# A change to a kernel

A Trainium2 kernel in raw Bass. Each change is traced through the code before it is run; then its result is given, and at the end why.

## The inputs

From the reference program:

~~~python
kernel_name = 'mk_metaformer_d1_conv_nchw128_r4_4e395d'
_drawn_inputs = setup_inputs
def setup_inputs(seed: int=0):
    np.random.seed(seed)
    _w = jnp.asarray
    def _rec_inputs():
        import jax
        import jax.numpy as jnp
        _gk = jax.random.key(seed)
        x = -7.109e-05 + 0.9999 * jax.random.normal(jax.random.fold_in(_gk, 1), (8, 32, 64, 64), jnp.float32)
        return x
    x = _rec_inputs()
    def _L0_conv_setup():
        import jax, jax.numpy as jnp
        import numpy as np
        HEADS = 4
        WS = 8
        EPS = 1e-06
        key = jax.random.key(seed)
        k1, k2, k3 = jax.random.split(key, 3)
        B, C, H, W = (8, 32, 64, 64)
        x = jax.random.normal(k1, (B, C, H, W), dtype=jnp.float32)
        norm_w = jnp.ones((C,), dtype=jnp.float32)
        norm_b = jnp.zeros((C,), dtype=jnp.float32)
        qkv_w = jax.random.normal(k2, (3 * C, C), dtype=jnp.float32) * C ** (-0.5)
        qkv_b = jnp.zeros((3 * C,), dtype=jnp.float32)
        proj_w = jax.random.normal(k3, (C, C), dtype=jnp.float32) * C ** (-0.5)
        proj_b = jnp.zeros((C,), dtype=jnp.float32)
        return {'x': x, 'norm_w': norm_w, 'norm_b': norm_b, 'qkv_w': qkv_w, 'qkv_b': qkv_b, 'proj_w': proj_w, 'proj_b': proj_b}
    _L0_conv_all = _L0_conv_setup()
    _L0_conv_in = {k: v for k, v in _L0_conv_all.items() if k in ('norm_w', 'norm_b', 'qkv_w', 'qkv_b', 'proj_w', 'proj_b')}
    del _L0_conv_all
    def _L0_ffn_setup():
        import jax, jax.numpy as jnp
        import numpy as np
        B, N, D, C, E, K = (8, 2048, 32, 32, 8, 2)
        key = jax.random.key(seed)
        k0, k1, k2 = jax.random.split(key, 3)
        x = jax.random.normal(k0, (B, N, D), dtype=jnp.float32)
        router_w = jax.random.normal(k1, (D, E), dtype=jnp.float32) * 0.05
        router_b = jnp.zeros((E,), dtype=jnp.float32)
        expert_w = jax.random.normal(k2, (E, D, C), dtype=jnp.float32) * (1.0 / np.sqrt(D))
        expert_b = jnp.zeros((E, C), dtype=jnp.float32)
        return {'x': x, 'router_w': router_w, 'router_b': router_b, 'expert_w': expert_w, 'expert_b': expert_b}
    _L0_ffn_all = _L0_ffn_setup()
    _L0_ffn_in = {k: v for k, v in _L0_ffn_all.items() if k in ('router_w', 'router_b', 'expert_w', 'expert_b')}
    del _L0_ffn_all
    return {'x': x, 'L0_conv_norm_w': _L0_conv_in['norm_w'], 'L0_conv_norm_b': _L0_conv_in['norm_b'], 'L0_conv_qkv_w': _L0_conv_in['qkv_w'], 'L0_conv_qkv_b': _L0_conv_in['qkv_b'], 'L0_conv_proj_w': _L0_conv_in['proj_w'], 'L0_conv_proj_b': _L0_conv_in['proj_b'], 'L0_ffn_router_w': _L0_ffn_in['router_w'], 'L0_ffn_router_b': _L0_ffn_in['router_b'], 'L0_ffn_expert_w': _L0_ffn_in['expert_w'], 'L0_ffn_expert_b': _L0_ffn_in['expert_b']}
def setup_inputs(seed=0):
    import zlib
    import numpy as np
    out = dict(_drawn_inputs(seed))
    spreads = {'L0_conv_norm_w': (1.0, 0.2),
     'L0_conv_norm_b': (0.0, 0.1),
     'L0_conv_qkv_b': (0.0, 0.1),
     'L0_conv_proj_b': (0.0, 0.1),
     'L0_ffn_router_b': (0.0, 0.1),
     'L0_ffn_expert_b': (0.0, 0.1)}
    factors = {}
    for name, (base, spread) in spreads.items():
        noise = np.random.default_rng([zlib.crc32(name.encode()), seed]).standard_normal(out[name].shape)
        drawn = base * np.exp(spread * noise) if base else spread * noise
        out[name] = jnp.asarray(drawn.astype(out[name].dtype))
    for name, factor in factors.items():
        out[name] = (out[name] * factor).astype(out[name].dtype)
    return out
~~~

## The kernel

This version passes the check below. Parts that the changes do not touch are left out, as marked.

~~~python
from contextlib import ExitStack
import concourse.bass as bass
from concourse import mybir
B, C, H, W = 8, 32, 64, 64
HEADS, WS, E = 4, 8, 8
D = C // HEADS
TOK = WS * WS
NW = W // WS
P = 128
IMG = P // C
GROUPS = B // IMG
CHUNK = WS * W
BANDS = H // WS
CHUNKS = GROUPS * BANDS
QUAD = 4
QUADS = CHUNKS // QUAD
PAIRS = IMG // 2
HALVES = HEADS // 2
SPLITS = 3
SCALE = float(D) ** -0.5
EPS_CONV, EPS_FFN, EPS_INST = 1e-6, 1e-5, 1e-6
WEIGHTS = (("c_centre", (P,)), ("c_mean", (C,)), ("c_spread", (QUAD, P)), ("c_eps", (3,)),
# ... lines 23 to 26 left out
FAR = -3.0e38
F32 = mybir.dt.float32
BF16 = mybir.dt.bfloat16
ALU = mybir.AluOpType
ACT = mybir.ActivationFunctionType
AX = mybir.AxisListType
def metaformer_block(nc, io):
    x_v = io["x"].rearrange("(g b) c y x -> g (b c) (y x)", b=IMG)
    out_v = io["out"].rearrange("(g b) c (n y) x -> (b c) g n (y x)", b=IMG, y=WS)
    with ExitStack() as ctx:
        def sb(name, shape, dt=F32):
            return ctx.enter_context(nc.sbuf_tensor(name, shape, dt))
        def sem(name):
            return ctx.enter_context(nc.semaphore(name))
# ... lines 41 to 47 left out
        t_norm = x_win
# ... lines 49 to 53 left out
        v_flat = v_cols[:].rearrange("p u g b n d -> p (u g b n d)")
# ... lines 55 to 65 left out
        k_sb = sb("k_sb", [P, CHUNK])
        neg_max = sb("neg_max", [P, 4, PAIRS * HEADS])
        gate_f32 = sb("gate_f32", [P, QUADS * CHUNK])
        g_work = sb("g_work", [P, 2, CHUNK])
        g_diff, g_exp = g_work[:, 0, :], g_work[:, 1, :]
        probs = late[:, :].rearrange("p (s n) -> p s n", s=4)
        o_tok = sb("o_tok", [P, 2, 16, 32])
        o_rden = sb("o_rden", [P, 2, 32])
        o_norm = sb("o_norm", [P, 2, 8, 32])
        o_chan = sb("o_chan", [P, CHUNK])
        gate_parts = sb("gate_parts", [P, SPLITS, CHUNK], BF16)
        gate_rows = sb("gate_rows", [P, QUADS * QUAD * CHUNK], BF16)
        def g3(k):
            return v_flat[:, k * CHUNK:(k + 1) * CHUNK].rearrange("p (g e) -> p g e", e=E)
        logit, logit_t, g_a, g_b, g_mask1, g_mask2, g_rest, gate_t = (
            v_flat[:, k * CHUNK:(k + 1) * CHUNK] for k in range(8))
        small = sb("small", [P, 6, CHUNK // E])
        weights = sb("weights_sb", [P, io["weights"].shape[1]])
        const, at = {}, 0
        for n, dims in WEIGHTS:
# ... lines 86 to 96 left out
        bank = [ctx.enter_context(nc.psum_tensor(f"bank{i}", [P, 512], F32)) for i in range(8)]
# ... lines 98 to 103 left out
        def norm_sems(tag):
            return {n: sem(f"{tag}_{n}") for n in
                    ("centred_ps", "squared", "var_ps", "std_ready", "rstd_ready", "rstd_ps", "normed")}
        ln1, ln2 = norm_sems("ln1"), norm_sems("ln2")
# ... lines 108 to 133 left out
        x2_done = sem("x2_done")
        logits_ps = sem("logits_ps")
        gate_step = sem("gate_step")
        gate_diff = sem("gate_diff")
        gate_part = sem("gate_part")
        gate_exp = sem("gate_exp")
        gates_in = sem("gates_in")
        x_rep_in = [sem(f"x_rep_in{u}") for u in range(2)]
# ... lines 142 to 144 left out
        summed = sem("summed")
        stored = sem("stored")
        out_free = sem("out_free")
        XC, NORMED, X2, SH, EXP, OT, SC, Y, SUM, OUT, ONE = 2, 2, 3, 2, 2, 2, 2, 2, 2, 2, 1
        GATE_OPS = 20
        block = ctx.enter_context(nc.Block())
        @block.sync
        def _(sp):
            per = BANDS // QUAD
            for q in range(QUADS):
                sp.dma_start(stage[:, q * QUAD * CHUNK:(q + 1) * QUAD * CHUNK],
                             x_v[q // per, :, (q % per) * QUAD * CHUNK:(q % per + 1) * QUAD * CHUNK]
                             ).then_inc(x_loaded[q], 16)
            def move_gates(ats):
                for j, at in enumerate(ats):
                    for s in range(SPLITS):
                        sp.dma_start(gate_rows[32 * s:32 * s + 32, bass.ds(at, CHUNK)],
                                     gate_parts[32 * j:32 * j + 32, s, :]).then_inc(gates_in, 16)
            def repeat_tokens(at, pair):
                for b in range(IMG):
                    for e in range(IMG):
                        sp.dma_start(x_rep[32 * e:32 * e + 32, pair, b, :, :].rearrange("p j n -> p (j n)"),
                                     t_norm[32 * b:32 * b + 32, bass.ds(at, 2 * CHUNK)]).then_inc(x_rep_in[pair], 16)
            sp.wait_ge(ln2["normed"], QUAD + NORMED)
            first = [j * CHUNK for j in range(QUAD)]
            repeat_tokens(first[0], 0)
            sp.wait_ge(gate_step, GATE_OPS + ONE)
            move_gates(first)
            repeat_tokens(first[2], 1)
            with sp.Fori(0, QUADS - 1) as q:
                used0 = sp.snap(q * QUAD + (2 + SUM))
                split, used1 = sp.snap(q * GATE_OPS + (2 * GATE_OPS + ONE)), sp.snap(q * QUAD + (4 + SUM))
                ats = [sp.snap(q * (QUAD * CHUNK) + (QUAD + j) * CHUNK) for j in range(QUAD)]
                sp.wait_ge(summed, used0)
                repeat_tokens(ats[0], 0)
                sp.wait_ge(gate_step, split)
                move_gates(ats)
                sp.wait_ge(summed, used1)
                repeat_tokens(ats[2], 1)
        @block.gpsimd
        def _(pool):
            pool.sem_inc(out_free, OUT)
            pool.memset(v_flat, 0.0).then_inc(filled, 1)
            pool.memset(gate_rows[:, :], 0.0).then_inc(filled, 1)
            pool.wait_ge(filled, 2)
            for b in range(2):
                pool.memset(v_cols[b * 64:b * 64 + 64, :, :, b, 1, :].rearrange("p u g d -> p (u g) d"),
                            1.0).then_inc(filled, 1)
                pool.wait_ge(filled, 3 + b)
            for q in range(QUADS):
                pool.wait_ge(x_loaded[q], 16)
                with pool.Fori(q * QUAD, (q + 1) * QUAD) as c:
                    pool.tensor_copy(
                        x_win[:, bass.ds(c * CHUNK, CHUNK)].rearrange("p (win y x) -> p win y x", win=NW, y=WS),
                        stage[:, bass.ds(c * CHUNK, CHUNK)].rearrange("p (y win x) -> p win y x", win=NW, y=WS),
                    ).then_inc(x_win_ready, 1)
            with pool.Fori(0, QUADS // 2) as i:
                for u in range(2):
                    for j in range(QUAD):
                        c = i * (2 * QUAD) + (u * QUAD + j)
                        pool.wait_ge(summed, c + 1 + SUM)
                        pool.dma_start(out_v[:, bass.ds(i, 1), u * QUAD + j, :].rearrange("p a n -> p (a n)"),
                                       out_sb[:, j % 2, :]).then_inc(stored, 16)
                        pool.wait_ge(stored, c * 16 + 16)
                        pool.sem_inc(out_free, 1)
        def centre(pe, sems, quad, j, source):
            c = quad * QUAD + j
            pe.wait_ge(sems["squared"], c + 1)
            nc.tensor.matmul(bank[j % 2][:, :], const["c_centre"][:, :], source(c),
                             start=True, stop=True).then_inc(sems["centred_ps"], 1)
        def variances(pe, sems, quad):
            pe.wait_ge(sems["std_ready"], quad + ONE)
            pe.wait_ge(sems["squared"], quad * QUAD + (QUAD + XC))
            for j in range(QUAD):
                last = nc.tensor.matmul(bank[2][32 * j:32 * j + 32, :], const["c_mean"][:, :], squares[:, j, :],
                                        start=True, stop=True)
            last.then_inc(sems["var_ps"], 1)
        def spread(pe, sems, quad, j, banks):
            c = quad * QUAD + j
            if j == 0:
                pe.wait_ge(sems["rstd_ready"], quad + (1 + ONE))
            pe.wait_ge(sems["normed"], c + (1 + NORMED - len(banks)))
            nc.tensor.matmul(bank[banks[j % len(banks)]][:, :], const["c_spread"][:, j, :], rstd[:, :],
                             start=True, stop=True).then_inc(sems["rstd_ps"], 1)
        def square(act, sems, quad, j, target):
            c = quad * QUAD + j
            act.wait_ge(sems["centred_ps"], c + 1)
            nc.scalar.activation(target[:, bass.ds(c * CHUNK, CHUNK)], bank[j % 2][:, :], ACT.Copy)
            if j == 0:
                act.wait_ge(sems["var_ps"], quad + ONE)
            nc.scalar.activation(squares[:, j, :], bank[j % 2][:, :], ACT.Square).then_inc(sems["squared"], 1)
        def deviations(act, sems, quad, eps):
            act.wait_ge(sems["var_ps"], quad + (1 + ONE))
            act.wait_ge(sems["rstd_ready"], quad + ONE)
            nc.scalar.activation(std[:, :], bank[2][:, :], ACT.Sqrt, bias=eps).then_inc(sems["std_ready"], 1)
        def reciprocals(dve, sems, quad):
            dve.wait_ge(sems["std_ready"], quad + (1 + ONE))
            dve.wait_ge(sems["rstd_ps"], quad * QUAD + ONE)
            nc.vector.reciprocal(rstd[:, :], std[:, :]).then_inc(sems["rstd_ready"], 1)
        def normalise(dve, sems, quad, j, target, banks):
            c = quad * QUAD + j
            at = bass.ds(c * CHUNK, CHUNK)
            dve.wait_ge(sems["rstd_ps"], c + (1 + ONE))
            nc.vector.tensor_tensor(target[:, at], target[:, at], bank[banks[j % len(banks)]][:, :],
                                    ALU.mult).then_inc(sems["normed"], 1)
        LN1_BANKS, LN2_BANKS = (3, 4), (3,)
        @block.tensor
        def _(pe):
            for s, k in ((proj_ps, ONE), (ln1["var_ps"], ONE), (ln2["var_ps"], ONE),
# ... lines 254 to 256 left out
            def natural(c):
                return stage[:, bass.ds(c * CHUNK, CHUNK)].rearrange("p (y win x) -> p win y x", win=NW, y=WS)
# ... lines 259 to 263 left out
            nc.tensor.matmul(bank[7][:, 0:1], const["c_wp"][:, :], const["c_vb"][:, :],
                             start=True, stop=True).then_inc(bias_ps, 1)
            variances(pe, ln1, 0)
            for q in range(1, QUADS):
# ... lines 268 to 275 left out
            def queries(m):
                pe.wait_ge(x_cur_ready, m + 1)
                pe.wait_ge(x2_done, m + 1)
                nc.tensor.matmul(bank[0][:, :], const["c_wq"][:, :], x_cur[:, :],
                                 start=True, stop=True).then_inc(q_ps, 1)
            def keys(m):
                pe.wait_ge(q_done, m + 1)
                nc.tensor.matmul(bank[0][:, :], const["c_wk"][:, :], x_cur[:, :],
                                 start=True, stop=True).then_inc(k_ps, 1)
            def values(m):
                pe.wait_ge(v_done, m * 2)
                for w in range(NW):
                    for hl in range(2):
                        last = nc.tensor.matmul(bank[1][64 * hl:64 * hl + 64, w * 64:w * 64 + 64],
                                                x_cur[:, w * TOK:w * TOK + TOK], const["c_wv"][:, hl, :],
                                                start=True, stop=True)
                last.then_inc(v_ps, 1)
# ... lines 293 to 302 left out
            def turn(n, w):
                pe.wait_ge(shifted_done, n * NW + (w + 1 + SH))
                pe.wait_ge(exp_done, n * NW + (w + 1))
                for k in range(PAIRS * HALVES):
                    last = nc.tensor.transpose(bank[4 + w % 2][:, k * P:k * P + P],
                                               shifted[:, w % 4, k * P:k * P + P], const["c_ident"][:, :])
                last.then_inc(turned_ps, 1)
# ... lines 310 to 324 left out
            def project(n, k_waits):
                pe.wait_ge(o_back, n * 2 + 2)
                pe.wait_ge(k_done, k_waits)
                nc.tensor.matmul(bank[0][:, :], const["c_wp"][:, :], o_chan[:, :],
                                 start=True, stop=True).then_inc(proj_ps, 1)
            def chunk(m, u, first=False, final=False):
                for w in range(NW):
                    score(m, u, w)
                    if not final:
                        if w == 1:
                            queries(m + 1)
                        if w == 2:
                            keys(m + 1)
                    if w >= 2:
                        turn(m, w - 2)
                    elif not first:
                        turn(m - 1, w - 2 + NW)
                    if w >= 3:
                        weigh(m, u, w - 3)
                    elif not first:
                        weigh(m - 1, 1 - u, w - 3 + NW)
                    if w == 4 and not final:
                        values(m + 1)
                    if w == 6 and not first:
                        project(m - 1, CHUNKS if final else m + 2)
# ... lines 350 to 364 left out
            pe.wait_ge(x2_done, CHUNKS + X2)
            def tokens(c):
                return act_all[:, bass.ds(c * CHUNK, CHUNK)]
            def router(quad):
                pe.wait_ge(ln2["normed"], quad * QUAD + (QUAD + NORMED))
                pe.wait_ge(ln2["std_ready"], quad + (1 + ONE))
                for j in range(QUAD):
                    last = nc.tensor.matmul(bank[2][:, :], const["c_router"][:, j, :],
                                            t_norm[:, bass.ds((quad * QUAD + j) * CHUNK, CHUNK)],
                                            start=(j == 0), stop=(j == QUAD - 1))
                last.then_inc(logits_ps, 1)
            def spread_gates(quad, j, k):
                at = (quad * QUAD + j) * CHUNK
                pe.wait_ge(scaled_done, (quad * QUAD + j) * 8 + (k + 1))
                nc.tensor.matmul(bank[4 + k % 2][:, :], gate_sel[:, k * P:(k + 1) * P], gate_rows[:, bass.ds(at, CHUNK)],
                                 start=True, stop=True).then_inc(gate_ps, 1)
            def expert(quad, j, k):
                b, eh = k // 2, k % 2
                pe.wait_ge(scaled_done, (quad * QUAD + j) * 8 + (k + 1 + SC))
                nc.tensor.matmul(bank[6 + j % 2][32 * b:32 * b + 32, :], const["c_we"][:, eh, :],
                                 scaled[:, k % 2, :], start=False, stop=(eh == 1),
                                 skip_group_check=True).then_inc(y_step, 1)
            def mixture(quad, last=False):
                pe.wait_ge(gates_in, quad * (QUAD * SPLITS * 16) + QUAD * SPLITS * 16)
                for j in range(QUAD):
                    c = quad * QUAD + j
                    pe.wait_ge(summed, c + 1)
                    nc.tensor.matmul(bank[6 + j % 2][:, :], const["c_eb"][:, j, :],
                                     gate_f32[:, bass.ds(quad * CHUNK, CHUNK)],
                                     start=True, stop=False, skip_group_check=True)
                    for k in range(2 * IMG + 1):
                        if k < 2 * IMG:
                            spread_gates(quad, j, k)
                        if k >= 1:
                            expert(quad, j, k - 1)
                        if last:
                            continue
                        if j == 0 and k < QUAD:
                            centre(pe, ln2, quad + 1, k, tokens)
                        if j == 0 and k == 6:
                            variances(pe, ln2, quad + 1)
                        if j == 1 and 1 <= k <= QUAD:
                            spread(pe, ln2, quad + 1, k - 1, LN2_BANKS)
                    if j == 1 and not last:
                        router(quad + 1)
            for j in range(QUAD):
                centre(pe, ln2, 0, j, tokens)
            variances(pe, ln2, 0)
            for j in range(QUAD):
                spread(pe, ln2, 0, j, LN2_BANKS)
            router(0)
            with pe.Fori(0, QUADS - 1) as q:
                mixture(q)
            mixture(QUADS - 1, last=True)
        @block.scalar
        def _(act):
            for sems in (ln1, ln2):
                act.sem_inc(sems["squared"], XC)
                act.sem_inc(sems["std_ready"], ONE)
# ... lines 424 to 438 left out
            def current(m):
                nc.scalar.activation(x_cur[:, :], act_all[:, bass.ds(m * CHUNK, CHUNK)], ACT.Identity,
                                     bias=inst_t[:, bass.ds(m, 1)], scale=inst_s[:, bass.ds(m, 1)]
                                     ).then_inc(x_cur_ready, 1)
            def copy_queries(m):
                act.wait_ge(q_ps, m + 1)
                act.wait_ge(q_masks, m)
                nc.scalar.activation(q_sb[:, :], bank[0][:, :], ACT.Identity, bias=qb_scaled[:, 0:1],
                                     scale=SCALE).then_inc(q_done, 1)
            def copy_keys(m):
                act.wait_ge(k_ps, m + 1)
                act.wait_ge(k_masks, m)
                nc.scalar.activation(k_sb[:, :], bank[0][:, :], ACT.Identity,
                                     bias=const["c_kb"][:, 0:1]).then_inc(k_done, 1)
            def mask_keys(m, u, h):
                if h == 0:
                    act.wait_ge(k_done, m + 1)
                one = nc.scalar.activation(k_head[:, u, h, :], k_sb[:, :], ACT.Copy,
                                           scale=const["c_masks"][:, IMG + h:IMG + h + 1])
                if h == HEADS - 1:
                    one.then_inc(k_masks, 1)
            def copy_values(m, u):
                act.wait_ge(v_ps, m + 1)
                for hl in range(2):
                    nc.scalar.activation(v_cols[64 * hl:64 * hl + 64, u, :, hl, 0, :],
                                         bank[1][64 * hl:64 * hl + 64, :].rearrange("p (g d) -> p g d", d=D),
                                         ACT.Copy).then_inc(v_done, 1)
            def exps(n, w):
                act.wait_ge(turned_ps, n * NW + (w + 1))
                nc.scalar.activation(probs[:, w % 4, :], bank[4 + w % 2][:, :], ACT.Exp).then_inc(exp_done, 1)
            def chunk(m, u, first=False, final=False):
                for w in range(NW):
                    if w >= 2:
                        exps(m, w - 2)
                    elif not first:
                        exps(m - 1, w - 2 + NW)
                    if not final:
                        if w == 0:
                            current(m + 1)
                        if w == 1:
                            copy_queries(m + 1)
                        if w == 2:
                            copy_keys(m + 1)
                        if 3 <= w < 3 + HEADS:
                            mask_keys(m + 1, 1 - u, w - 3)
                        if w == 5:
                            copy_values(m + 1, 1 - u)
# ... lines 486 to 498 left out
            chunk(CHUNKS - 1, 1, final=True)
            exps(CHUNKS - 1, NW - 2)
            exps(CHUNKS - 1, NW - 1)
            def prepare(quad):
                for j in range(QUAD):
                    square(act, ln2, quad, j, t_norm)
                deviations(act, ln2, quad, const["c_eps"][:, 1:2])
                act.wait_ge(gate_diff, quad + 1)
                nc.scalar.activation(g_exp, g_diff, ACT.Exp).then_inc(gate_exp, 1)
            prepare(0)
            with act.Fori(0, QUADS - 1) as q:
                prepare(q + 1)
        @block.vector
        def _(dve):
            for s, k in ((ln1["normed"], NORMED), (ln2["normed"], NORMED), (x2_done, X2), (o_turned, OT),
# ... lines 514 to 521 left out
            nc.vector.tensor_tensor(proj_bias[:, :], bank[7][:, 0:1], const["c_pb"][:, :],
                                    ALU.add).then_inc(biases_ready, 1)
            def statistics(quad):
                for j in range(QUAD):
                    c = quad * QUAD + j
                    dve.wait_ge(ln1["normed"], c + (1 + NORMED))
                    nc.vector.bn_stats(stats[:, bass.ds(c, 1), :].rearrange("p a s -> p (a s)"),
                                       act_all[:, bass.ds(c * CHUNK, CHUNK)]).then_inc(stats_done, 1)
            reciprocals(dve, ln1, 0)
            with dve.Fori(0, QUADS - 1) as q:
# ... lines 532 to 556 left out
            def mask_queries(m, u, b):
                dve.wait_ge(q_done, m + 1)
                one = nc.vector.tensor_scalar(q_img[:, u, :, b, :], q_sb[:, :].rearrange("p (win t) -> p win t", win=NW),
                                              const["c_masks"][:, b:b + 1], None, ALU.mult)
                if b == IMG - 1:
                    one.then_inc(q_masks, 1)
# ... lines 563 to 589 left out
            def residual(n):
                dve.wait_ge(proj_ps, n + 1 + ONE)
                at = bass.ds(n * CHUNK, CHUNK)
                nc.vector.scalar_tensor_tensor(out=act_all[:, at], in0=bank[0][:, :], scalar=proj_bias[:, 0:1],
                                               in1=x_win[:, at], op0=ALU.add, op1=ALU.add).then_inc(x2_done, 1)
            def chunk(m, u, first=False, final=False):
                for w in range(NW):
                    shift(m, w)
                    if 3 <= w < 3 + IMG and not final:
                        mask_queries(m + 1, 1 - u, w - 3)
                    if w == 3 and not first:
                        outputs(m - 1, 1)
                    if w == NW - 1:
                        if not first:
                            residual(m - 1)
                        outputs(m, 0)
# ... lines 606 to 614 left out
            residual(CHUNKS - 1)
            def wide(k):
                return small[:, k, :].unsqueeze(2).to_broadcast([P, CHUNK // E, E])
            def g(t):
                return t.rearrange("p (g e) -> p g e", e=E)
            def gates(quad, first=False):
                steps = [0]
                def link(ins):
                    steps[0] += 1
                    ins.then_inc(gate_step, 1)
                    dve.wait_ge(gate_step, quad * GATE_OPS + (steps[0] + ONE))
                v = nc.vector
                rank8 = const["c_rank"][:, :].unsqueeze(1).to_broadcast([P, CHUNK // E, E])
                dve.wait_ge(logits_ps, quad + 1)
                link(v.tensor_scalar(logit, bank[2][:, :], const["c_rb"][:, 0:1], None, ALU.add))
                link(v.transpose(logit_t, logit))
                link(v.tensor_reduce(small[:, 0, :], g(logit_t), AX.X, ALU.max))
                link(v.tensor_tensor(g(g_a), g(logit_t), wide(0), ALU.is_equal))
                link(v.tensor_tensor(g(g_b), g(g_a), rank8, ALU.mult))
                link(v.tensor_reduce(small[:, 1, :], g(g_b), AX.X, ALU.max))
                link(v.tensor_tensor(g(g_mask1), g(g_b), wide(1), ALU.is_equal))
                link(v.scalar_tensor_tensor(out=g_rest, in0=g_mask1, scalar=FAR, in1=logit_t,
                                            op0=ALU.mult, op1=ALU.add))
                link(v.tensor_reduce(small[:, 2, :], g(g_rest), AX.X, ALU.max))
                link(v.tensor_tensor(g(g_a), g(g_rest), wide(2), ALU.is_equal))
                link(v.tensor_tensor(g(g_b), g(g_a), rank8, ALU.mult))
                link(v.tensor_reduce(small[:, 3, :], g(g_b), AX.X, ALU.max))
                link(v.tensor_tensor(g(g_mask2), g(g_b), wide(3), ALU.is_equal))
                v.tensor_tensor(g(g_diff), g(logit_t), wide(0), ALU.subtract).then_inc(gate_diff, 1)
                link(v.tensor_tensor(g_a, g_mask1, g_mask2, ALU.add))
                dve.wait_ge(gate_exp, quad + 1)
                link(v.tensor_tensor(g_b, g_exp, g_a, ALU.mult))
                link(v.tensor_reduce(small[:, 4, :], g(g_b), AX.X, ALU.add))
                link(v.reciprocal(small[:, 5, :], small[:, 4, :]))
                link(v.tensor_tensor(g(gate_t), g(g_b), wide(5), ALU.mult))
                f32 = g_rest
                link(v.transpose(f32, gate_t))
                if not first:
                    dve.wait_ge(gates_in, quad * (QUAD * SPLITS * 16))
                v.tensor_copy(gate_parts[:, 0, :], f32).then_inc(gate_part, 1)
                v.tensor_copy(gate_f32[:, bass.ds(quad * CHUNK, CHUNK)], f32)
                dve.wait_ge(gate_part, quad * 3 + 1)
                v.tensor_tensor(g_a, f32, gate_parts[:, 0, :], ALU.subtract).then_inc(gate_part, 1)
                dve.wait_ge(gate_part, quad * 3 + 2)
                v.tensor_copy(gate_parts[:, 1, :], g_a).then_inc(gate_part, 1)
                dve.wait_ge(gate_part, quad * 3 + 3)
                link(v.tensor_tensor(gate_parts[:, 2, :], g_a, gate_parts[:, 1, :], ALU.subtract))
                assert steps[0] == GATE_OPS, steps
            def mixture(quad, last=False):
                for j in range(QUAD):
                    c = quad * QUAD + j
                    if j % 2 == 0:
                        dve.wait_ge(x_rep_in[j // 2], quad * (IMG * IMG * 16) + IMG * IMG * 16)
                    for k in range(2 * IMG):
                        dve.wait_ge(gate_ps, c * 8 + (k + 1))
                        dve.wait_ge(y_step, c * 8 + (k + 1))
                        nc.vector.tensor_tensor(scaled[:, k % 2, :], x_rep[:, j // 2, k // 2, j % 2, :],
                                                bank[4 + k % 2][:, :], ALU.mult).then_inc(scaled_done, 1)
                        if last:
                            continue
                        if j == 1 and 2 <= k < 2 + QUAD:
                            normalise(dve, ln2, quad + 1, k - 2, t_norm, LN2_BANKS)
                        if j == 2 and k == 1:
                            gates(quad + 1)
                    dve.wait_ge(y_step, c * 8 + (8 + Y))
                    dve.wait_ge(out_free, c + 1)
                    nc.vector.tensor_tensor(
                        out_sb[:, j % 2, :].rearrange("p (y win x) -> p win y x", win=NW, y=WS),
                        bank[6 + j % 2][:, :].rearrange("p (win y x) -> p win y x", win=NW, y=WS),
                        act_all[:, bass.ds(c * CHUNK, CHUNK)].rearrange("p (win y x) -> p win y x", win=NW, y=WS),
                        ALU.add).then_inc(summed, 1)
                    if j == 0 and not last:
                        reciprocals(dve, ln2, quad + 1)
            reciprocals(dve, ln2, 0)
            for j in range(QUAD):
                normalise(dve, ln2, 0, j, t_norm, LN2_BANKS)
            gates(0, first=True)
            with dve.Fori(0, QUADS - 1) as q:
                mixture(q)
            mixture(QUADS - 1, last=True)
def _layout(i):
    import numpy as np
    f = np.float32
    eye = np.eye(IMG, dtype=f)
    w = {k[len("L0_"):]: np.asarray(v) for k, v in i.items() if k != "x"}
    qkv = w["conv_qkv_w"].reshape(3, C, C)
    qkv_b = w["conv_qkv_b"].reshape(3, C)
    def per_image(block):
        out = np.zeros((IMG, block.shape[0], IMG, block.shape[1]), f)
        for b in range(IMG):
            out[b, :, b, :] = block
        return out.reshape(IMG * block.shape[0], IMG * block.shape[1])
    def column(v):
        return np.tile(v, IMG).reshape(P, 1)
    wv = np.zeros((IMG, C, 2, IMG, HALVES, D), f)
    for b in range(IMG):
        wv[b, :, :, b] = qkv[2].T.reshape(C, HALVES, 2, D).transpose(0, 2, 1, 3)
    eb = np.zeros((QUAD, IMG, E, QUAD, IMG, C), f)
    for j in range(QUAD):
        for b in range(IMG):
            eb[j, b, :, j, b, :] = w["ffn_expert_b"]
    spread = np.zeros((QUAD, IMG, E, QUAD, IMG, C), f)
    router = np.zeros((IMG, C, QUAD, QUAD, IMG, E), f)
    for b in range(IMG):
        for j in range(QUAD):
            router[b, :, j, j, b, :] = w["ffn_router_w"]
    gate = np.zeros((QUAD, IMG, E, IMG, 2, IMG, C), f)
    for b in range(IMG):
        for j in range(QUAD):
            spread[j, b, 0, j, b, :] = 1
        for e in range(E):
            gate[:SPLITS, b, e, b, e // 4, e % 4, :] = 1
    masks = np.zeros((IMG, HEADS, D, IMG + HEADS), f)
    for b in range(4):
        masks[b, :, :, b] = 1
        masks[:, b, :, IMG + b] = 1
    c = {
        "c_centre": per_image(np.eye(C, dtype=f) - f(1 / C)),
        "c_mean": np.repeat(per_image(np.full((C, 1), 1 / C, f)), E, axis=1),
        "c_spread": spread.reshape(P, QUAD, P),
        "c_eps": np.tile(np.array([EPS_CONV, EPS_FFN, EPS_INST], f), (P, 1)),
        "c_ident": np.eye(P, dtype=f),
        "c_wq": per_image(qkv[0].T), "c_wk": per_image(qkv[1].T), "c_wv": wv.reshape(P, 2, IMG * HALVES * D),
        "c_qb": column(qkv_b[0]), "c_kb": column(qkv_b[1]), "c_vb": column(qkv_b[2]),
        "c_wp": per_image(w["conv_proj_w"].T), "c_pb": column(w["conv_proj_b"]),
        "c_nw": column(w["conv_norm_w"]), "c_nb": column(w["conv_norm_b"]),
        "c_masks": masks.reshape(P, IMG + HEADS),
        "c_router": router.reshape(P, QUAD, P), "c_rb": np.tile(w["ffn_router_b"], P // E).reshape(P, 1),
        "c_rank": np.tile(np.arange(E, 0, -1, dtype=f), (P, 1)),
        "c_we": w["ffn_expert_w"].reshape(2, P, C).transpose(1, 0, 2),
        "c_eb": eb.reshape(P, QUAD, P),
    }
    return {"x": np.asarray(i["x"]), "gate_sel": gate.reshape(P, 2 * IMG * P),
            "weights": np.concatenate([c[n].reshape(P, -1) for n, _ in WEIGHTS], axis=1)}
def kernel(**inputs):
# ... lines 750 to 755 left out
    io = {n: nc.dram_tensor(n if n != "x" else "in_x", a.shape, _mybir.dt.from_np(a.dtype), kind="ExternalInput").ap()
          for n, a in arrays.items()}
    io["out"] = nc.dram_tensor("out_0", (B, C, H, W), _mybir.dt.float32, kind="ExternalOutput").ap()
# ... lines 759 to 762 left out
~~~

## The check

Each version is built for the chip and then run in the instruction-level simulator with its race detector on. The run must end, and the outputs must be finite and agree with the reference within bounds. A version can fail by a data race, a semaphore race, a deadlock, NaN or inf, wrong values, a read of memory that it has not written, or a refusal by the build. The simulator fills memory that was never written with NaN and refuses most reads of bytes that still belong to an earlier tile.

## Change 1, to the kernel above

~~~diff
--- before.py
+++ after.py
@@ -66,8 +66,6 @@
         k_sb = sb("k_sb", [P, CHUNK])
         neg_max = sb("neg_max", [P, 4, PAIRS * HEADS])
         gate_f32 = sb("gate_f32", [P, QUADS * CHUNK])
-        g_work = sb("g_work", [P, 2, CHUNK])
-        g_diff, g_exp = g_work[:, 0, :], g_work[:, 1, :]
         probs = late[:, :].rearrange("p (s n) -> p s n", s=4)
         o_tok = sb("o_tok", [P, 2, 16, 32])
         o_rden = sb("o_rden", [P, 2, 32])
@@ -75,11 +73,9 @@
         o_chan = sb("o_chan", [P, CHUNK])
         gate_parts = sb("gate_parts", [P, SPLITS, CHUNK], BF16)
         gate_rows = sb("gate_rows", [P, QUADS * QUAD * CHUNK], BF16)
-        def g3(k):
-            return v_flat[:, k * CHUNK:(k + 1) * CHUNK].rearrange("p (g e) -> p g e", e=E)
         logit, logit_t, g_a, g_b, g_mask1, g_mask2, g_rest, gate_t = (
             v_flat[:, k * CHUNK:(k + 1) * CHUNK] for k in range(8))
-        small = sb("small", [P, 6, CHUNK // E])
+        small = sb("small", [P, 9, CHUNK // E])
         weights = sb("weights_sb", [P, io["weights"].shape[1]])
         const, at = {}, 0
         for n, dims in WEIGHTS:
@@ -134,8 +130,6 @@
         x2_done = sem("x2_done")
         logits_ps = sem("logits_ps")
         gate_step = sem("gate_step")
-        gate_diff = sem("gate_diff")
-        gate_part = sem("gate_part")
         gate_exp = sem("gate_exp")
         gates_in = sem("gates_in")
         x_rep_in = [sem(f"x_rep_in{u}") for u in range(2)]
@@ -146,7 +140,7 @@
         stored = sem("stored")
         out_free = sem("out_free")
         XC, NORMED, X2, SH, EXP, OT, SC, Y, SUM, OUT, ONE = 2, 2, 3, 2, 2, 2, 2, 2, 2, 2, 1
-        GATE_OPS = 20
+        GATE_OPS = 26
         block = ctx.enter_context(nc.Block())
         @block.sync
         def _(sp):
@@ -165,12 +159,12 @@
                     for e in range(IMG):
                         sp.dma_start(x_rep[32 * e:32 * e + 32, pair, b, :, :].rearrange("p j n -> p (j n)"),
                                      t_norm[32 * b:32 * b + 32, bass.ds(at, 2 * CHUNK)]).then_inc(x_rep_in[pair], 16)
+            first = [j * CHUNK for j in range(QUAD)]
             sp.wait_ge(ln2["normed"], QUAD + NORMED)
-            first = [j * CHUNK for j in range(QUAD)]
             repeat_tokens(first[0], 0)
+            repeat_tokens(first[2], 1)
             sp.wait_ge(gate_step, GATE_OPS + ONE)
             move_gates(first)
-            repeat_tokens(first[2], 1)
             with sp.Fori(0, QUADS - 1) as q:
                 used0 = sp.snap(q * QUAD + (2 + SUM))
                 split, used1 = sp.snap(q * GATE_OPS + (2 * GATE_OPS + ONE)), sp.snap(q * QUAD + (4 + SUM))
@@ -247,7 +241,7 @@
             dve.wait_ge(sems["rstd_ps"], c + (1 + ONE))
             nc.vector.tensor_tensor(target[:, at], target[:, at], bank[banks[j % len(banks)]][:, :],
                                     ALU.mult).then_inc(sems["normed"], 1)
-        LN1_BANKS, LN2_BANKS = (3, 4), (3,)
+        LN1_BANKS, LN2_BANKS = (3, 4), (3, 0, 1)
         @block.tensor
         def _(pe):
             for s, k in ((proj_ps, ONE), (ln1["var_ps"], ONE), (ln2["var_ps"], ONE),
@@ -365,14 +359,15 @@
             pe.wait_ge(x2_done, CHUNKS + X2)
             def tokens(c):
                 return act_all[:, bass.ds(c * CHUNK, CHUNK)]
-            def router(quad):
-                pe.wait_ge(ln2["normed"], quad * QUAD + (QUAD + NORMED))
-                pe.wait_ge(ln2["std_ready"], quad + (1 + ONE))
-                for j in range(QUAD):
-                    last = nc.tensor.matmul(bank[2][:, :], const["c_router"][:, j, :],
-                                            t_norm[:, bass.ds((quad * QUAD + j) * CHUNK, CHUNK)],
-                                            start=(j == 0), stop=(j == QUAD - 1))
-                last.then_inc(logits_ps, 1)
+            def router(quad, j):
+                if j == 0:
+                    pe.wait_ge(ln2["normed"], quad * QUAD + (QUAD + NORMED))
+                    pe.wait_ge(ln2["std_ready"], quad + (1 + ONE))
+                one = nc.tensor.matmul(bank[2][:, :], const["c_router"][:, j, :],
+                                       t_norm[:, bass.ds((quad * QUAD + j) * CHUNK, CHUNK)],
+                                       start=(j == 0), stop=(j == QUAD - 1), skip_group_check=True)
+                if j == QUAD - 1:
+                    one.then_inc(logits_ps, 1)
             def spread_gates(quad, j, k):
                 at = (quad * QUAD + j) * CHUNK
                 pe.wait_ge(scaled_done, (quad * QUAD + j) * 8 + (k + 1))
@@ -384,38 +379,44 @@
                 nc.tensor.matmul(bank[6 + j % 2][32 * b:32 * b + 32, :], const["c_we"][:, eh, :],
                                  scaled[:, k % 2, :], start=False, stop=(eh == 1),
                                  skip_group_check=True).then_inc(y_step, 1)
-            def mixture(quad, last=False):
+            def next_norm(quad, at):
+                if at in (1, 3, 5, 7):
+                    centre(pe, ln2, quad, at // 2, tokens)
+                if at == 9:
+                    pe.wait_ge(gate_step, (quad - 1) * GATE_OPS + (1 + ONE))
+                    variances(pe, ln2, quad)
+                if at in (15, 17, 19, 21):
+                    spread(pe, ln2, quad, (at - 15) // 2, LN2_BANKS)
+                if at in (24, 26, 28, 30):
+                    router(quad, (at - 24) // 2)
+            def mixture(quad, norm_next=False):
                 pe.wait_ge(gates_in, quad * (QUAD * SPLITS * 16) + QUAD * SPLITS * 16)
                 for j in range(QUAD):
-                    c = quad * QUAD + j
-                    pe.wait_ge(summed, c + 1)
+                    pe.wait_ge(summed, quad * QUAD + (j + 1))
                     nc.tensor.matmul(bank[6 + j % 2][:, :], const["c_eb"][:, j, :],
                                      gate_f32[:, bass.ds(quad * CHUNK, CHUNK)],
                                      start=True, stop=False, skip_group_check=True)
-                    for k in range(2 * IMG + 1):
-                        if k < 2 * IMG:
-                            spread_gates(quad, j, k)
+                    for k in range(2 * IMG):
+                        spread_gates(quad, j, k)
                         if k >= 1:
                             expert(quad, j, k - 1)
-                        if last:
-                            continue
-                        if j == 0 and k < QUAD:
-                            centre(pe, ln2, quad + 1, k, tokens)
-                        if j == 0 and k == 6:
-                            variances(pe, ln2, quad + 1)
-                        if j == 1 and 1 <= k <= QUAD:
-                            spread(pe, ln2, quad + 1, k - 1, LN2_BANKS)
-                    if j == 1 and not last:
-                        router(quad + 1)
-            for j in range(QUAD):
-                centre(pe, ln2, 0, j, tokens)
-            variances(pe, ln2, 0)
-            for j in range(QUAD):
-                spread(pe, ln2, 0, j, LN2_BANKS)
-            router(0)
-            with pe.Fori(0, QUADS - 1) as q:
-                mixture(q)
-            mixture(QUADS - 1, last=True)
+                        if norm_next:
+                            next_norm(quad + 2, j * 2 * IMG + k)
+                    expert(quad, j, 2 * IMG - 1)
+            for quad in range(2):
+                for j in range(QUAD):
+                    centre(pe, ln2, quad, j, tokens)
+                if quad == 1:
+                    pe.wait_ge(gate_step, 1 + ONE)
+                variances(pe, ln2, quad)
+                for j in range(QUAD):
+                    spread(pe, ln2, quad, j, LN2_BANKS)
+                for j in range(QUAD):
+                    router(quad, j)
+            with pe.Fori(0, QUADS - 2) as q:
+                mixture(q, norm_next=True)
+            mixture(QUADS - 2)
+            mixture(QUADS - 1)
         @block.scalar
         def _(act):
             for sems in (ln1, ln2):
@@ -499,15 +500,20 @@
             chunk(CHUNKS - 1, 1, final=True)
             exps(CHUNKS - 1, NW - 2)
             exps(CHUNKS - 1, NW - 1)
-            def prepare(quad):
+            def layer_norm(quad):
                 for j in range(QUAD):
                     square(act, ln2, quad, j, t_norm)
                 deviations(act, ln2, quad, const["c_eps"][:, 1:2])
-                act.wait_ge(gate_diff, quad + 1)
-                nc.scalar.activation(g_exp, g_diff, ACT.Exp).then_inc(gate_exp, 1)
-            prepare(0)
-            with act.Fori(0, QUADS - 1) as q:
-                prepare(q + 1)
+            def gate_exps(quad):
+                act.wait_ge(gate_step, quad * GATE_OPS + (10 + ONE))
+                nc.scalar.activation(small[:, 5, :], small[:, 4, :], ACT.Exp).then_inc(gate_exp, 1)
+            layer_norm(0)
+            gate_exps(0)
+            layer_norm(1)
+            with act.Fori(0, QUADS - 2) as q:
+                layer_norm(q + 2)
+                gate_exps(q + 1)
+            gate_exps(QUADS - 1)
         @block.vector
         def _(dve):
             for s, k in ((ln1["normed"], NORMED), (ln2["normed"], NORMED), (x2_done, X2), (o_turned, OT),
@@ -617,65 +623,88 @@
                 return small[:, k, :].unsqueeze(2).to_broadcast([P, CHUNK // E, E])
             def g(t):
                 return t.rearrange("p (g e) -> p g e", e=E)
-            def gates(quad, first=False):
-                steps = [0]
-                def link(ins):
-                    steps[0] += 1
-                    ins.then_inc(gate_step, 1)
-                    dve.wait_ge(gate_step, quad * GATE_OPS + (steps[0] + ONE))
-                v = nc.vector
-                rank8 = const["c_rank"][:, :].unsqueeze(1).to_broadcast([P, CHUNK // E, E])
-                dve.wait_ge(logits_ps, quad + 1)
-                link(v.tensor_scalar(logit, bank[2][:, :], const["c_rb"][:, 0:1], None, ALU.add))
-                link(v.transpose(logit_t, logit))
-                link(v.tensor_reduce(small[:, 0, :], g(logit_t), AX.X, ALU.max))
-                link(v.tensor_tensor(g(g_a), g(logit_t), wide(0), ALU.is_equal))
-                link(v.tensor_tensor(g(g_b), g(g_a), rank8, ALU.mult))
-                link(v.tensor_reduce(small[:, 1, :], g(g_b), AX.X, ALU.max))
-                link(v.tensor_tensor(g(g_mask1), g(g_b), wide(1), ALU.is_equal))
-                link(v.scalar_tensor_tensor(out=g_rest, in0=g_mask1, scalar=FAR, in1=logit_t,
-                                            op0=ALU.mult, op1=ALU.add))
-                link(v.tensor_reduce(small[:, 2, :], g(g_rest), AX.X, ALU.max))
-                link(v.tensor_tensor(g(g_a), g(g_rest), wide(2), ALU.is_equal))
-                link(v.tensor_tensor(g(g_b), g(g_a), rank8, ALU.mult))
-                link(v.tensor_reduce(small[:, 3, :], g(g_b), AX.X, ALU.max))
-                link(v.tensor_tensor(g(g_mask2), g(g_b), wide(3), ALU.is_equal))
-                v.tensor_tensor(g(g_diff), g(logit_t), wide(0), ALU.subtract).then_inc(gate_diff, 1)
-                link(v.tensor_tensor(g_a, g_mask1, g_mask2, ALU.add))
-                dve.wait_ge(gate_exp, quad + 1)
-                link(v.tensor_tensor(g_b, g_exp, g_a, ALU.mult))
-                link(v.tensor_reduce(small[:, 4, :], g(g_b), AX.X, ALU.add))
-                link(v.reciprocal(small[:, 5, :], small[:, 4, :]))
-                link(v.tensor_tensor(g(gate_t), g(g_b), wide(5), ALU.mult))
-                f32 = g_rest
-                link(v.transpose(f32, gate_t))
-                if not first:
-                    dve.wait_ge(gates_in, quad * (QUAD * SPLITS * 16))
-                v.tensor_copy(gate_parts[:, 0, :], f32).then_inc(gate_part, 1)
-                v.tensor_copy(gate_f32[:, bass.ds(quad * CHUNK, CHUNK)], f32)
-                dve.wait_ge(gate_part, quad * 3 + 1)
-                v.tensor_tensor(g_a, f32, gate_parts[:, 0, :], ALU.subtract).then_inc(gate_part, 1)
-                dve.wait_ge(gate_part, quad * 3 + 2)
-                v.tensor_copy(gate_parts[:, 1, :], g_a).then_inc(gate_part, 1)
-                dve.wait_ge(gate_part, quad * 3 + 3)
-                link(v.tensor_tensor(gate_parts[:, 2, :], g_a, gate_parts[:, 1, :], ALU.subtract))
-                assert steps[0] == GATE_OPS, steps
-            def mixture(quad, last=False):
+            v = nc.vector
+            rank8 = const["c_rank"][:, :].unsqueeze(1).to_broadcast([P, CHUNK // E, E])
+            best, second, best_rank, second_rank, gap, e_gap, total, p_best, p_second = range(9)
+            def gates(quad, n, first=False):
+                if n == 0:
+                    dve.wait_ge(logits_ps, quad + 1)
+                else:
+                    dve.wait_ge(gate_step, quad * GATE_OPS + (n + ONE))
+                if n == 0:
+                    one = v.tensor_scalar(logit, bank[2][:, :], const["c_rb"][:, 0:1], None, ALU.add)
+                elif n == 1:
+                    one = v.transpose(logit_t, logit)
+                elif n == 2:
+                    one = v.tensor_reduce(small[:, best, :], g(logit_t), AX.X, ALU.max)
+                elif n == 3:
+                    one = v.tensor_tensor(g(g_a), g(logit_t), wide(best), ALU.is_equal)
+                elif n == 4:
+                    one = v.tensor_tensor(g(g_b), g(g_a), rank8, ALU.mult)
+                elif n == 5:
+                    one = v.tensor_reduce(small[:, best_rank, :], g(g_b), AX.X, ALU.max)
+                elif n == 6:
+                    one = v.tensor_tensor(g(g_mask1), g(g_b), wide(best_rank), ALU.is_equal)
+                elif n == 7:
+                    one = v.scalar_tensor_tensor(out=g_rest, in0=g_mask1, scalar=FAR, in1=logit_t,
+                                                 op0=ALU.mult, op1=ALU.add)
+                elif n == 8:
+                    one = v.tensor_reduce(small[:, second, :], g(g_rest), AX.X, ALU.max)
+                elif n == 9:
+                    one = v.tensor_tensor(small[:, gap, :], small[:, second, :], small[:, best, :], ALU.subtract)
+                elif n == 10:
+                    one = v.tensor_tensor(g(g_a), g(g_rest), wide(second), ALU.is_equal)
+                elif n == 11:
+                    one = v.tensor_tensor(g(g_b), g(g_a), rank8, ALU.mult)
+                elif n == 12:
+                    one = v.tensor_reduce(small[:, second_rank, :], g(g_b), AX.X, ALU.max)
+                elif n == 13:
+                    one = v.tensor_tensor(g(g_mask2), g(g_b), wide(second_rank), ALU.is_equal)
+                elif n == 14:
+                    dve.wait_ge(gate_exp, quad + 1)
+                    one = v.tensor_scalar(small[:, total, :], small[:, e_gap, :], 1.0, None, ALU.add)
+                elif n == 15:
+                    one = v.reciprocal(small[:, p_best, :], small[:, total, :])
+                elif n == 16:
+                    one = v.tensor_tensor(small[:, p_second, :], small[:, e_gap, :], small[:, p_best, :], ALU.mult)
+                elif n == 17:
+                    one = v.tensor_tensor(g(g_a), g(g_mask1), wide(p_best), ALU.mult)
+                elif n == 18:
+                    one = v.tensor_tensor(g(g_b), g(g_mask2), wide(p_second), ALU.mult)
+                elif n == 19:
+                    one = v.tensor_tensor(gate_t, g_a, g_b, ALU.add)
+                elif n == 20:
+                    one = v.transpose(g_rest, gate_t)
+                elif n == 21:
+                    one = v.tensor_copy(gate_f32[:, bass.ds(quad * CHUNK, CHUNK)], g_rest)
+                elif n == 22:
+                    if not first:
+                        dve.wait_ge(gates_in, quad * (QUAD * SPLITS * 16))
+                    one = v.tensor_copy(gate_parts[:, 0, :], g_rest)
+                elif n == 23:
+                    one = v.tensor_tensor(g_a, g_rest, gate_parts[:, 0, :], ALU.subtract)
+                elif n == 24:
+                    one = v.tensor_copy(gate_parts[:, 1, :], g_a)
+                else:
+                    one = v.tensor_tensor(gate_parts[:, 2, :], g_a, gate_parts[:, 1, :], ALU.subtract)
+                one.then_inc(gate_step, 1)
+            def mixture(quad, gate_next=False, norm_next=False):
                 for j in range(QUAD):
                     c = quad * QUAD + j
                     if j % 2 == 0:
                         dve.wait_ge(x_rep_in[j // 2], quad * (IMG * IMG * 16) + IMG * IMG * 16)
                     for k in range(2 * IMG):
+                        n = j * 2 * IMG + k
                         dve.wait_ge(gate_ps, c * 8 + (k + 1))
                         dve.wait_ge(y_step, c * 8 + (k + 1))
                         nc.vector.tensor_tensor(scaled[:, k % 2, :], x_rep[:, j // 2, k // 2, j % 2, :],
                                                 bank[4 + k % 2][:, :], ALU.mult).then_inc(scaled_done, 1)
-                        if last:
-                            continue
-                        if j == 1 and 2 <= k < 2 + QUAD:
-                            normalise(dve, ln2, quad + 1, k - 2, t_norm, LN2_BANKS)
-                        if j == 2 and k == 1:
-                            gates(quad + 1)
+                        if gate_next and n < GATE_OPS:
+                            gates(quad + 1, n)
+                        if norm_next and n == 12:
+                            reciprocals(dve, ln2, quad + 2)
+                        if norm_next and n in (16, 18, 20, 22):
+                            normalise(dve, ln2, quad + 2, (n - 16) // 2, t_norm, LN2_BANKS)
                     dve.wait_ge(y_step, c * 8 + (8 + Y))
                     dve.wait_ge(out_free, c + 1)
                     nc.vector.tensor_tensor(
@@ -683,15 +712,18 @@
                         bank[6 + j % 2][:, :].rearrange("p (win y x) -> p win y x", win=NW, y=WS),
                         act_all[:, bass.ds(c * CHUNK, CHUNK)].rearrange("p (win y x) -> p win y x", win=NW, y=WS),
                         ALU.add).then_inc(summed, 1)
-                    if j == 0 and not last:
-                        reciprocals(dve, ln2, quad + 1)
-            reciprocals(dve, ln2, 0)
-            for j in range(QUAD):
-                normalise(dve, ln2, 0, j, t_norm, LN2_BANKS)
-            gates(0, first=True)
-            with dve.Fori(0, QUADS - 1) as q:
-                mixture(q)
-            mixture(QUADS - 1, last=True)
+            def layer_norm(quad):
+                reciprocals(dve, ln2, quad)
+                for j in range(QUAD):
+                    normalise(dve, ln2, quad, j, t_norm, LN2_BANKS)
+            layer_norm(0)
+            for n in range(GATE_OPS):
+                gates(0, n, first=True)
+            layer_norm(1)
+            with dve.Fori(0, QUADS - 2) as q:
+                mixture(q, gate_next=True, norm_next=True)
+            mixture(QUADS - 2, gate_next=True)
+            mixture(QUADS - 1)
 def _layout(i):
     import numpy as np
     f = np.float32
~~~

### Trace

1. Hunks in order.
 - Allocation: `g_work` and the unused `g3` go, `small` grows from 6 to 9 rows, and semaphores `gate_diff` and `gate_part` go.
 - `GATE_OPS` goes from 20 to 26.
 - Sync: the first `repeat_tokens(first[2], 1)` moves before the `gate_step` wait.
 - `LN2_BANKS` becomes `(3, 0, 1)`.
 - PE: `router` is split per `j` on bank 2; `next_norm` spreads `centre`, `variances`, `spread` and `router` for quad+2 over 32 slots; the prologue covers quads 0 and 1; the loop runs `QUADS - 2`.
 - ACT: `layer_norm` and `gate_exps` are separated; `Exp` runs on `small` rows 4 to 5.
 - DVE: `gates(quad, n)` is one op per slot, with a new softmax form; `reciprocals` sits at n=12 and `normalise` at 16, 18, 20, 22.

2. Space and names. `small` grows by 3*64*4 = 768 bytes per partition and `g_work` frees 4096, so the total falls. The waits on `gate_diff` and `gate_part` had no offset (`quad + 1`, `quad * 3 + 1`), so no priming line for them is implied. The printed code no longer uses either name.

3. Numbers. CHUNKS = 16 and QUADS = 4. Fori loops with `QUADS - 2` run q = 0, 1. Norms: quads 0 and 1 in the prologue, quads 2 and 3 in mixtures 0 and 1. Gates: 0 in the prologue, 1, 2, 3 in mixtures 0, 1, 2. ACT exps: 0; then 1 and 2 in the loop; then 3. All counts match.

4. Gate arithmetic. Rows: best 0, second 1, best_rank 2, second_rank 3, gap 4, e_gap 5, total 6, p_best 7, p_second 8. n=9 writes second minus best, ACT takes exp, n=14 adds 1, n=15 takes the reciprocal, n=16 multiplies. This is the two-way softmax, equal to the former exp(l - max) times mask over its sum. Masks still break ties by rank. n=17 to 19 combine; n=20 transposes into `g_rest`; n=21 to 25 make the float copy and the three bf16 parts. Every row is written before it is read.

5. Gate ordering on DVE. For n>0, `dve.wait_ge(gate_step, quad * GATE_OPS + (n + ONE))` demands that all n earlier ops of this quad, and all earlier quads, have completed. n=0 of quad 1 has no such wait: does it overwrite something still in use? It writes `logit`, whose only reader, n=1 of quad 0, was waited for by n=2. `g_a`, last read by n=25, is rewritten at n=3, after a count that includes n=25.

6. ACT exp. `gate_step >= quad*26 + 11` means n=0..9 done, and n=9 is the writer of gap. n=14 waits `gate_exp >= quad + 1`. Overwriting gap for the next quad comes after that wait. Overwriting e_gap comes after the next quad's n=9, past n=16 of the former.

7. `LN2_BANKS` of three. `spread` waits `normed >= c + (1 + 2 - 3)` = c; with 2 primed this means c-2 normalises done. Banks by j: 3, 0, 1, 3. j=3 (c=3): normed >= 3 means c=0 was normalised, and bank 3 is free. Suspicion: j=0 of the next quad (c=4) also uses bank 3, last read by c=3, while the wait of 4 means only c=0 and 1. Is c=3 covered? `router(0, 0)` on the same PE stream waited `normed >= 6`, all four, before `centre` of quad 1. In mixtures the quad+1 router likewise precedes the next centres in PE program order, in slots 24 to 30 of the previous trip or in the prologue. Covered.

8. Banks 0 and 1 are now shared with `centre`. Could spread j=1 overwrite bank 0 while ACT still reads it for squares? `variances`, earlier on PE, waits `squared >= quad*4 + 6`, so all four squares have completed. Could the next `centre` overwrite bank 0 before normalise j=1 reads it? The router wait of step 7 stands between. Attention users of banks 0 and 1 ended before `x2_done >= CHUNKS + X2`. The `wait_ge(normed, 0)` at c=0 is trivially met; other trivial waits such as `out_free >= 1` with OUT=2 already occur.

9. Bank 2. Writers are variances and router; readers are deviations (ACT) and gates n=0 (DVE). Variances(2) waits `gate_step >= 1*26 + 2`, so gates(1,0) has read the logits, and `std_ready >= quad + ONE`, so the former deviations are done. Router j=0 waits `std_ready >= quad + 2`. The four router matmuls accumulate across slots with experts between them. The Trainium skill's PSUM page says a starting matmul clears written-bits only in its own bank and quadrants; the interleaved ones target banks 4 to 7, so the group survives. `skip_group_check=True` is set.

10. Deadlock, mixture(0). PE slot i needs DVE scaled through i-1; DVE n needs PE's spread_gates at n, hence PE past the norm work of n-1.
 - PE slot 9 needs gates(1,0) (DVE n=0) and ACT's squares of quad 2, fed by slots 1, 3, 5, 7. ACT reaches these after layer_norm(1).
 - `square` j=0 needs `var_ps >= 3`: variances(1) ran in the prologue. Deviations(2) needs `rstd_ready >= 3`: reciprocals(1) did too.
 - DVE n=12 `reciprocals` needs std_ready after slot 9, and rstd_ps >= 9: the spreads of quads 0 and 1 are done.
 - DVE n=14 needs gate_exp 2: ACT finishes layer_norm(2), then needs gate_step 37, given by n=9. No cycle.
 - PE slot 15 needs rstd_ready from n=12. Slot 21 needs normed >= 11, given by n=16. DVE n=16, 18, 20, 22 need spreads at 15, 17, 19, 21, each one slot before. Router at 24 needs n=22.
 Trip q=1 repeats this; gate_exps(1) has already run by then.

11. Deadlock in the prologue. PE variances(1) waits `gate_step >= 2`: gates(0,0) follows router(0). PE spread(1) waits for DVE layer_norm(1), after all 26 gate ops; their only cross wait is gate_exp 1, and ACT issues gate_exps(0) before layer_norm(1). n=22 skips `gates_in` with `first=True`. No circle.

12. Sync. `split` for q=0 is 53 = 2*26 + 1, which gates(1) reaches at j=3, k=1 of mixture 0. `repeat_tokens(ats[0], 0)` waits summed >= 4, which used to imply normalise of quad 1 within mixture 0. Now quad 1 is normalised in the prologue and quad q+1 in mixture q-1; each precedes the awaited sum on DVE, whose queue the Trainium skill calls strict FIFO. Pair 1's early copy for quad 0 reads chunks 2 and 3, covered by `normed >= 6`. Its destination is not rewritten until summed `used1`.

13. `gate_parts` and gate_f32. n=22 for quad 1 waits gates_in >= 192, the moves of quad 0; n=23 to 25 follow. PE reads gate_f32 after gates_in, which follows gate_step including n=21.

14. Other buffers. `rstd` is rewritten after `rstd_ps` counts all four spreads. `squares` is rewritten after `var_ps`. `t_norm` chunks of quad+2 are disjoint from the chunks the DMAs are reading. `x_rep`'s allocation is left out; pair 0 is already written at this point in the former version, and attention work has ended by then.

15. Weighing. The riskiest new access is spread and normalise on banks 0 and 1, shared with `centre`; the router line `pe.wait_ge(ln2["normed"], quad * QUAD + (QUAD + NORMED))` and the `squared` wait in variances close it. No fault was found in the printed lines; a pass is the forecast.

Verdict before the run: it passes the check (chance of passing: 88 in 100).

### Result

The version passed the check.

## Why change 1 passed

A near version deadlocked:

~~~text
DeadlockException: Deadlock detected!
simulate(): machine quiescent with 6 timeline(s) still parked — deadlock:
  Core 0: DVE waits for PE, PE waits for ACT, ACT waits for DVE.
  The program has branches, so an instruction said to be still to come may never run.
  Core 0: DVE is stuck at I-3121 (EventSemaphore, just before kernel.py:700): gate_ps (Sem156) is 6 and must be >= 7. PE I-1472 (Matmult, kernel.py:374) adds 1 on each pass of its loop, and PE is stuck in that loop at I-3802; 95 more instructions would add to it.
[cut]
~~~

From that version to this one:

~~~diff
--- before.py
+++ after.py
@@ -512,6 +512,6 @@
             layer_norm(1)
             with act.Fori(0, QUADS - 2) as q:
+                layer_norm(q + 2)
                 gate_exps(q + 1)
-                layer_norm(q + 2)
             gate_exps(QUADS - 1)
         @block.vector
~~~

The change moves the LN2 work of quad+2 into the mixture of quad, so ACT must serve two consumers in one trip: `centre` on PE needs `squared`, and the gate chain on DVE needs `gate_exp`. The order of the two calls in ACT's loop decides the case. In trip 0 the passing order runs `layer_norm(q + 2)` first. Its squares are fed by `centre` in slots 1, 3, 5 and 7, and its deviations by `variances` in slot 9, none of which needs an exp of quad 1. Then `gate_exps(q + 1)` waits for `gate_step` 26 + 11 = 37, given by n=9, before n=14 asks for it.

The near version puts `gate_exps(q + 1)` first. ACT waits for 37. After quads 0 and 1 `squared` stands at 2 + 8 = 10, so `centre` passes for c=8 and c=9, but c=10, in slot 5, needs 11. PE stops there, having issued `spread_gates` for slots 0 to 5. That is the message's "gate_ps (Sem156) is 6 and must be >= 7", with DVE waiting for PE, PE for ACT, and ACT for DVE. By then `gate_step` is likely 1 + 26 + 6 = 33. The rule comes from the code's waits and the message: a wait early in one engine's program holds back everything after it.

On a chip. No chip run of this version is shown, and a pass in the simulator leaves that open.

The trace in hindsight. The forecast was right. Step 10 decided it: it follows ACT through `layer_norm(2)` before the wait for `gate_step` 37 and finds no cycle. It traced the printed order without trying the reverse, which is the order that deadlocks.

Step 11 is false in "their only cross wait is gate_exp 1": n=0 also waits on `logits_ps` for 1, given by `router(0, 3)`, which PE issues earlier, so its conclusion stands.

The recounts of 28, 37, 53, 192 and normed 11 hold. Step 14 leaned on the left-out `x_rep` allocation; the pass shows no fault there in the simulator. Priming of several semaphores is also in left-out lines.

To carry over. When work for a later iteration is spread over slots of the current one, check on each helper engine which of its blocking waits comes first, and count how many slots the other engines can advance before that wait is met.
